# Attention operand stacking: direct SBUF-to-SBUF copies of the split q and k parts, with a repacked row layout for the augmented score operands

A Trainium2 kernel in raw Bass, reviewed for correctness before it was run.

## The reference

~~~python
import numpy as np
import jax
import jax.numpy as jnp
def _softmax(x, axis=-1):
    return jax.nn.softmax(x, axis=axis)
def _gelu(x):
    return jax.nn.gelu(x, approximate=True)
def _silu(x):
    return jax.nn.silu(x)
def _sigmoid(x):
    return jax.nn.sigmoid(x)
def _layernorm(x, axis=-1, eps=1e-05):
    m = jnp.mean(x, axis=axis, keepdims=True)
    v = jnp.var(x, axis=axis, keepdims=True)
    return (x - m) / jnp.sqrt(v + eps)
def _scatter_add(tgt, idx, src, axis=0):
    return tgt.at[idx].add(src)
def _segment_sum(src, seg, n):
    return jax.ops.segment_sum(src, seg, n)
kernel_name = 'mk_macaron_d1_jaxref_r8_9ff5e4'
def setup_inputs(seed: int=0):
    np.random.seed(seed)
    _w = jnp.asarray
    def _L0_attn_setup():
        import jax, jax.numpy as jnp
        import numpy as np
        import math
        D_MODEL = 128
        N_HEADS = 16
        HEAD_DIM = D_MODEL // N_HEADS
        LAMBDA_INIT = 0.8 - 0.6 * math.exp(-0.3 * 0)
        EPS = 1e-06
        def _rope_cache(seq_len, head_dim, dtype):
            half = head_dim // 2
            inv_freq = 1.0 / 10000.0 ** (jnp.arange(half, dtype=jnp.float32) / max(half, 1))
            ang = jnp.arange(seq_len, dtype=jnp.float32)[:, None] * inv_freq[None, :]
            return (jnp.cos(ang).astype(dtype)[None, None], jnp.sin(ang).astype(dtype)[None, None])
        def _apply_rope(x, cos, sin):
            half = x.shape[-1] // 2
            x1, x2 = (x[..., :half], x[..., half:])
            return jnp.concatenate([x1 * cos - x2 * sin, x1 * sin + x2 * cos], axis=-1)
        key = jax.random.key(seed)
        ks = jax.random.split(key, 16)
        B, S, D = (2, 256, D_MODEL)
        s = 0.02
        return {'x': jax.random.normal(ks[0], (B, S, D), jnp.float32), 'Wq': jax.random.normal(ks[1], (2 * D, D), jnp.float32) * s, 'bq': jnp.zeros((2 * D,), jnp.float32), 'Wk': jax.random.normal(ks[2], (2 * D, D), jnp.float32) * s, 'bk': jnp.zeros((2 * D,), jnp.float32), 'Wv': jax.random.normal(ks[3], (D, D), jnp.float32) * s, 'bv': jnp.zeros((D,), jnp.float32), 'Wo': jax.random.normal(ks[4], (D, D), jnp.float32) * s, 'bo': jnp.zeros((D,), jnp.float32), 'head_norm_w': jnp.ones((N_HEADS, HEAD_DIM), jnp.float32), 'lq1': jax.random.normal(ks[5], (N_HEADS, HEAD_DIM), jnp.float32) * 0.1, 'lk1': jax.random.normal(ks[6], (N_HEADS, HEAD_DIM), jnp.float32) * 0.1, 'lq2': jax.random.normal(ks[7], (N_HEADS, HEAD_DIM), jnp.float32) * 0.1, 'lk2': jax.random.normal(ks[8], (N_HEADS, HEAD_DIM), jnp.float32) * 0.1}
    _L0_attn_in = _L0_attn_setup()
    def _L0_ffn_setup():
        import jax, jax.numpy as jnp
        import numpy as np
        DIM = 128
        NUM_EXPERTS = 8
        ACTIVE_EXPERTS = 2
        EXPERT_DIM = 256
        key = jax.random.key(seed)
        k1, k2, k3, k4 = jax.random.split(key, 4)
        x = jax.random.normal(k1, (1, 256, DIM), dtype=jnp.float32)
        gate_w = jax.random.normal(k2, (NUM_EXPERTS, DIM), dtype=jnp.float32) * 0.02
        balance_bias = jnp.zeros((NUM_EXPERTS,), dtype=jnp.float32)
        w1 = jax.random.normal(k3, (NUM_EXPERTS, EXPERT_DIM, DIM), dtype=jnp.float32) * 0.02
        w2 = jax.random.normal(k4, (NUM_EXPERTS, DIM, EXPERT_DIM), dtype=jnp.float32) * 0.02
        return {'x': x, 'gate_w': gate_w, 'balance_bias': balance_bias, 'w1': w1, 'w2': w2}
    _L0_ffn_in = _L0_ffn_setup()
    _d = {'L0_attn_x': _L0_attn_in['x'], 'L0_attn_Wq': _L0_attn_in['Wq'], 'L0_attn_bq': _L0_attn_in['bq'], 'L0_attn_Wk': _L0_attn_in['Wk'], 'L0_attn_bk': _L0_attn_in['bk'], 'L0_attn_Wv': _L0_attn_in['Wv'], 'L0_attn_bv': _L0_attn_in['bv'], 'L0_attn_Wo': _L0_attn_in['Wo'], 'L0_attn_bo': _L0_attn_in['bo'], 'L0_attn_head_norm_w': _L0_attn_in['head_norm_w'], 'L0_attn_lq1': _L0_attn_in['lq1'], 'L0_attn_lk1': _L0_attn_in['lk1'], 'L0_attn_lq2': _L0_attn_in['lq2'], 'L0_attn_lk2': _L0_attn_in['lk2'], 'L0_ffn_gate_w': _L0_ffn_in['gate_w'], 'L0_ffn_balance_bias': _L0_ffn_in['balance_bias'], 'L0_ffn_w1': _L0_ffn_in['w1'], 'L0_ffn_w2': _L0_ffn_in['w2']}
    _x0 = _d['L0_attn_x']
    _d['L0_attn_x'] = jax.random.normal(jax.random.fold_in(jax.random.key(seed), 1), (32, 256, 128), dtype=_x0.dtype)
    del _x0
    return _d
def reference(L0_attn_x, L0_attn_Wq, L0_attn_bq, L0_attn_Wk, L0_attn_bk, L0_attn_Wv, L0_attn_bv, L0_attn_Wo, L0_attn_bo, L0_attn_head_norm_w, L0_attn_lq1, L0_attn_lk1, L0_attn_lq2, L0_attn_lk2, L0_ffn_gate_w, L0_ffn_balance_bias, L0_ffn_w1, L0_ffn_w2):
    def _L0_attn_ref(x, Wq, bq, Wk, bk, Wv, bv, Wo, bo, head_norm_w, lq1, lk1, lq2, lk2):
        import jax, jax.numpy as jnp
        import numpy as np
        import math
        D_MODEL = 128
        N_HEADS = 16
        HEAD_DIM = D_MODEL // N_HEADS
        LAMBDA_INIT = 0.8 - 0.6 * math.exp(-0.3 * 0)
        EPS = 1e-06
        def _rope_cache(seq_len, head_dim, dtype):
            half = head_dim // 2
            inv_freq = 1.0 / 10000.0 ** (jnp.arange(half, dtype=jnp.float32) / max(half, 1))
            ang = jnp.arange(seq_len, dtype=jnp.float32)[:, None] * inv_freq[None, :]
            return (jnp.cos(ang).astype(dtype)[None, None], jnp.sin(ang).astype(dtype)[None, None])
        def _apply_rope(x, cos, sin):
            half = x.shape[-1] // 2
            x1, x2 = (x[..., :half], x[..., half:])
            return jnp.concatenate([x1 * cos - x2 * sin, x1 * sin + x2 * cos], axis=-1)
        B, S, D = x.shape
        H, hd = (N_HEADS, HEAD_DIM)
        dtype = x.dtype
        q = (x @ Wq.T + bq).reshape(B, S, H, 2 * hd).transpose(0, 2, 1, 3)
        k = (x @ Wk.T + bk).reshape(B, S, H, 2 * hd).transpose(0, 2, 1, 3)
        v = (x @ Wv.T + bv).reshape(B, S, H, hd).transpose(0, 2, 1, 3)
        q1, q2 = (q[..., :hd], q[..., hd:])
        k1, k2 = (k[..., :hd], k[..., hd:])
        cos, sin = _rope_cache(S, hd, dtype)
        q1, q2 = (_apply_rope(q1, cos, sin), _apply_rope(q2, cos, sin))
        k1, k2 = (_apply_rope(k1, cos, sin), _apply_rope(k2, cos, sin))
        scale = 1.0 / math.sqrt(hd)
        s1 = jnp.einsum('bhqd,bhkd->bhqk', q1, k1) * scale
        s2 = jnp.einsum('bhqd,bhkd->bhqk', q2, k2) * scale
        causal = jnp.triu(jnp.ones((S, S), bool), k=1)
        neg = jnp.finfo(dtype).min
        s1 = jnp.where(causal, neg, s1)
        s2 = jnp.where(causal, neg, s2)
        a1 = jax.nn.softmax(s1, axis=-1)
        a2 = jax.nn.softmax(s2, axis=-1)
        lam = LAMBDA_INIT + jnp.exp(jnp.sum(lq1 * lk1, -1)) - jnp.exp(jnp.sum(lq2 * lk2, -1))
        attn = a1 - lam.astype(dtype)[None, :, None, None] * a2
        out = jnp.einsum('bhqk,bhkd->bhqd', attn, v)
        rms = jnp.mean(out * out, axis=-1, keepdims=True)
        out = out * jax.lax.rsqrt(rms + EPS)
        out = out * head_norm_w[None, :, None, :]
        out = out * (1.0 - LAMBDA_INIT)
        out = out.transpose(0, 2, 1, 3).reshape(B, S, D)
        return out @ Wo.T + bo
    def _L0_ffn_ref(x, gate_w, balance_bias, w1, w2):
        import jax, jax.numpy as jnp
        import numpy as np
        DIM = 128
        NUM_EXPERTS = 8
        ACTIVE_EXPERTS = 2
        EXPERT_DIM = 256
        B, S, D = x.shape
        T = B * S
        xf = x.reshape(T, D)
        gate_logits = jnp.einsum('td,ed->te', xf, gate_w)
        gate_scores = jax.nn.sigmoid(gate_logits + balance_bias)
        topk_scores, topk_idx = jax.lax.top_k(gate_scores, ACTIVE_EXPERTS)
        topk_scores = topk_scores / (topk_scores.sum(axis=-1, keepdims=True) + 1e-06)
        comb = jnp.zeros((T, NUM_EXPERTS), dtype=x.dtype)
        comb = comb.at[jnp.arange(T)[:, None], topk_idx].add(topk_scores)
        h = jax.nn.silu(jnp.einsum('td,ehd->teh', xf, w1))
        expert_out = jnp.einsum('teh,edh->ted', h, w2)
        out = jnp.einsum('te,ted->td', comb, expert_out)
        return out.reshape(B, S, D)
    x = L0_attn_x
    x = x + 0.5 * _L0_ffn_ref(_layernorm(x, axis=-1), L0_ffn_gate_w, L0_ffn_balance_bias, L0_ffn_w1, L0_ffn_w2)
    x = x + _L0_attn_ref(_layernorm(x, axis=-1), L0_attn_Wq, L0_attn_bq, L0_attn_Wk, L0_attn_bk, L0_attn_Wv, L0_attn_bv, L0_attn_Wo, L0_attn_bo, L0_attn_head_norm_w, L0_attn_lq1, L0_attn_lk1, L0_attn_lq2, L0_attn_lk2)
    x = x + 0.5 * _L0_ffn_ref(_layernorm(x, axis=-1), L0_ffn_gate_w, L0_ffn_balance_bias, L0_ffn_w1, L0_ffn_w2)
    return x
_drawn_inputs = setup_inputs
def setup_inputs(seed=0):
    import zlib
    import numpy as np
    out = dict(_drawn_inputs(seed))
    spreads = {'L0_attn_bq': (0.0, 0.8),
     'L0_attn_bk': (0.0, 0.8),
     'L0_attn_bv': (0.0, 0.1),
     'L0_attn_bo': (0.0, 0.1),
     'L0_attn_head_norm_w': (1.0, 0.2),
     'L0_ffn_balance_bias': (0.0, 2.0)}
    factors = {'L0_attn_Wq': 8.0,
     'L0_attn_Wk': 8.0,
     'L0_attn_lq1': 8.0,
     'L0_attn_lk1': 8.0,
     'L0_attn_lq2': 8.0,
     'L0_attn_lk2': 8.0,
     'L0_ffn_gate_w': 25.721}
    for name, (base, spread) in spreads.items():
        noise = np.random.default_rng([zlib.crc32(name.encode()), seed]).standard_normal(out[name].shape)
        drawn = base * np.exp(spread * noise) if base else spread * noise
        out[name] = jnp.asarray(drawn.astype(out[name].dtype))
    for name, factor in factors.items():
        out[name] = (out[name] * factor).astype(out[name].dtype)
    return out
~~~

## The kernel before

This version passed the check below.

Parts that the change does not touch are left out, as marked.

~~~python
import math
from contextlib import ExitStack
import numpy as np
import concourse.bass as bass
from concourse import mybir
F32 = mybir.dt.float32
F32R = mybir.dt.float32r
BF16 = mybir.dt.bfloat16
U32 = mybir.dt.uint32
ALU = mybir.AluOpType
ACT = mybir.ActivationFunctionType
AX = mybir.AxisListType
P = 128
D = 128
B, S = 32, 256
T = B * S
H, HD = 16, 8
HS = 2 * H
LAMBDA_INIT = 0.8 - 0.6 * math.exp(-0.3 * 0)
RMS_EPS = 1e-6
LN_EPS = 1e-5
SCALE = 1.0 / math.sqrt(HD)
E, EH = 8, 256
MASKED = -1e30
# ... lines 25 to 31 left out
FT = 512
FB = T // FT
FTT = FT // P
HC = E * EH // P
HE = EH // P
NX = 3
NH = 4
NUP = 2
SCALE_LAG, LOW_LAG, DOWN_LAG = 1, 2, 3
POOL_LOW = (3, 4, 5, 6, 7)
PRODUCTS = ((0, 0), (0, 1), (1, 0))
LOW_ROW = 32
class Block:
# ... lines 45 to 50 left out
    def slot(self):
        return self.c % NX
    def uses(self, per=1):
        return self.r * per + (self.c // NX + 1) * per
    def shift(self, n):
# ... lines 56 to 68 left out
def ffn(nc, tag, x_in, x_out, w):
    with ExitStack() as ctx:
        def sb(name, shape, dt=F32):
            return ctx.enter_context(nc.sbuf_tensor(f"{tag}_{name}", shape, dt))
        def ps(name, shape, dt=F32):
            return ctx.enter_context(nc.psum_tensor(f"{tag}_{name}", shape, dt))
        def sem(name):
            return ctx.enter_context(nc.semaphore(f"{tag}_{name}"))
# ... lines 77 to 152 left out
        LN, GATE = 3, 13
        ON_DVE = E - len(POOL_LOW)
        def wait_low(engine, b, e):
# ... lines 156 to 158 left out
            if e in POOL_LOW:
                wait(engine, low_by_pool, b.at(len(POOL_LOW), before + 1))
            else:
                wait(engine, low_by_dve, b.at(ON_DVE, e - before + 1))
        weights = ((gate_w, gate_ws), (w1, w1s), (w2, w2s))
        with nc.Block() as block:
            @block.sync
            def _(sp):
# ... lines 167 to 171 left out
                for name, dst in (("gate_w", gate_w), ("w1", w1), ("w2", w2)):
                    sp.dma_start(dst[:], w[name]).then_inc(weights_in, 16)
                sp.dma_start(gate_b[:], w["gate_b"].partition_broadcast(P)).then_inc(weights_in, 16)
                def body(b):
# ... lines 176 to 185 left out
            def _(pool):
# ... lines 187 to 201 left out
                def ln_rstd(b):
                    wait(pool, ln_step, b.at(LN, 3))
                    nc.gpsimd.tensor_tensor(rstd[:], var_eps[:], minus_half[:], ALU.pow).then_inc(rstd_ready, 1)
                def gate_exp(b, part):
                    wait(pool, z_ready, b.at(1, 1))
                    k = slice(part * FTT // 2, (part + 1) * FTT // 2)
# ... lines 208 to 274 left out
            def _(dve):
                def ln_stats(b):
                    wait(dve, x_in_s[b.slot()], b.uses(16))
                    for t in range(FTT):
                        last = nc.vector.bn_stats(stats[:, t], x[:, b.slot(), t])
# ... lines 280 to 297 left out
                def logits(b):
                    wait(dve, logits_done, b.at(1, 1))
                    nc.vector.scalar_tensor_tensor(out=nz[:], in0=gate_ps[:, 0:FTT * E].rearrange("p (t e) -> p t e", e=E),
                                                   scalar=-1.0, in1=gate_b[:].unsqueeze(1).to_broadcast([P, FTT, E]),
                                                   op0=ALU.mult, op1=ALU.subtract).then_inc(z_ready, 1)
                def gate(b, part):
                    def round_of(n, *operations):
                        wait_apart(dve, gate_step, b.at(GATE, n))
# ... lines 306 to 410 left out
            def _(pe):
# ... lines 412 to 430 left out
                def up_product(b, e):
                    if b.exists():
                        wait(pe, silu_ready, b.at(E, e - NUP + 1))
                        for k in range(HE):
                            col = (HE * e + k) * P
                            for n, (a1, a2) in enumerate(PRODUCTS):
                                last = nc.tensor.matmul(up[:, e % NUP, k], w1s[a1][:, col:col + P], xts[a2][:, b.slot()],
                                                        start=(n == 0), stop=(n == 2))
# ... lines 439 to 446 left out
                def down_product(b, e):
                    if b.exists():
# ... lines 449 to 451 left out
                        for k in range(HE):
                            col = (HE * e + k) * D
                            for n, (a1, a2) in enumerate(PRODUCTS):
                                last = nc.tensor.matmul(y[:], w2s[a1][:, col:col + D], hts[a2][:, e % NH, k],
                                                        start=(e == 0 and k == 0 and n == 0),
# ... lines 457 to 471 left out
                        if e == 2 and ahead.exists():
                            if b.c == -1:
                                pe.wait_ge(split_low, 1)
                            gate_logits(ahead)
                        spread_weight(*b.behind(e, SCALE_LAG))
                        up_product(b, e)
                        if e == 0 and ahead.exists():
                            transpose_x(ahead)
                        if e == 0 and b.exists():
                            transpose_comb(b)
                        down_product(*b.behind(e, DOWN_LAG))
                        if e == 3 and b.shift(-1).exists():
                            transpose_y(b.shift(-1))
                blocks(pe, body)
NSLOT = 3
NP = 12
TERMS = ((0, 0), (0, 1), (0, 2), (1, 0), (1, 1), (2, 0))
ROWS = len(TERMS) * HD
AUG = 52
QB = S // P
NC4 = 4
VW = 32
ORDER = [("XT", 0), ("T", 6), ("QK", 0), ("NM", 0), ("QK", 1), ("S", 0), ("S", 1), ("T", 7), ("T", 8), ("S", 2),
         ("S", 3), ("T", 9), ("S", 4), ("T", 10), ("S", 5), ("T", 11), ("S", 6), ("S", 7), ("T", 0), ("V", 0),
         ("T", 1), ("T", 2), ("NT", 0), ("NT", 1), ("OT", 0), ("S", 8), ("OP", 0), ("S", 9), ("T", 3), ("S", 10),
         ("T", 4), ("S", 11), ("T", 5)]
AFTER = {
    "rotate 0": ("T", 6), "rotate 1": ("T", 7),
    "left 0": ("T", 8), "left 1": ("T", 9), "low 0": ("T", 10), "low 1": ("T", 0),
    "high 0": ("QK", 1), "high 1": ("T", 8), "mid 0": ("T", 9), "mid 1": ("T", 10),
    "weigh 0": ("T", 5), "weigh 1": ("T", 7), "weigh 2": ("T", 11), "weigh 3": ("T", 0),
    "copy 0": ("T", 5), "copy 1": ("T", 7), "copy 2": ("T", 11), "copy 3": ("T", 0),
    "streams": ("T", 4), "ms": ("XT", 0), "rms": ("T", 6), "newton": ("S", 1), "scaled": ("T", 0),
    "stats": ("S", 7), "rstd": ("S", 8), "normalise": ("S", 10),
}
GROUP_OFFSET = (-1, -2, -2, -2)
UNITS = {"XT": 1, "QK": 2, "V": 1, "S": 12, "T": 12, "NT": 2, "OT": 1, "OP": 1, "NM": 1}
# ... lines 509 to 512 left out
class Turn:
    def __init__(self, r, c, looped):
        self.r, self.c, self.looped = r, c, looped
    def runs(self, off):
        return self.looped or 0 <= self.c + off < B
    def at(self, off, per=1, add=0):
        return self.r * (3 * per) + ((self.c + off) * per + add)
    def slot(self, off):
        return (self.c + off) % NSLOT
    def uses(self, off, per=1):
        return self.r * per + ((self.c + off) // NSLOT + 1) * per
def turns(engine, body, first):
    start = 4
    for i in range(first, start):
        body(Turn(0, i, False))
    n = (B - 2 - start) // NSLOT
    with engine.Fori(0, n) as r:
        for k in range(NSLOT):
            body(Turn(r, start + k, True))
    for i in range(start + NSLOT * n, B + 3):
        body(Turn(0, i, False))
def attention(nc, tag, x_in, x_out, w):
    stack_q = nc.dram_tensor(f"{tag}_stack_q", (NSLOT, 2 * HD, len(TERMS), H // 2, 2 * S), BF16).ap()
    stack_k = nc.dram_tensor(f"{tag}_stack_k", (NSLOT, 2 * HD, len(TERMS), H // 2, 2 * S), BF16).ap()
    ones = nc.dram_tensor(f"{tag}_ones", (3, H * S), BF16).ap()
    max_rows = nc.dram_tensor(f"{tag}_max_rows", (NSLOT, 2 * 3 * H, S), BF16).ap()
    with ExitStack() as ctx:
        def sb(name, shape, dt=F32):
            return ctx.enter_context(nc.sbuf_tensor(f"{tag}_{name}", shape, dt))
        def ps(name, shape, dt=F32):
            return ctx.enter_context(nc.psum_tensor(f"{tag}_{name}", shape, dt))
        def sem(name):
            return ctx.enter_context(nc.semaphore(f"{tag}_{name}"))
        wqk = sb("wqk", [P, 2 * NC4, P])
        bqk = sb("bqk", [P, 2 * NC4])
        wv = sb("wv", [P, D])
        bv = sb("bv", [P, D])
        wo = sb("wo", [P, D])
        bo = sb("bo", [P, D])
        rope = sb("rope", [P, 2, S])
        norm_w = sb("norm_w", [P, D])
        lam_in = sb("lam_in", [P, 4, D])
# ... lines 555 to 562 left out
        minus_half = sb("minus_half", [P, QB])
        x = sb("x", [P, NSLOT, QB, D])
        xr = sb("xr", [P, NSLOT, QB, D])
        xrb = sb("xrb", [P, QB, D])
        xo = sb("xo", [P, NSLOT, QB, D])
        stats = sb("stats", [P, QB, 6])
        mean_var = sb("mean_var", [P, QB, 2])
# ... lines 570 to 575 left out
        left = sb("left", [P, 2, 2 * S])
        parts = sb("parts", [P, 2, 3, 2 * S], BF16)
        qs = sb("qs", [2 * AUG, NSLOT, H, S], BF16)
        kd = sb("kd", [2 * AUG, NSLOT, 2, H, S], BF16)
        v = sb("v", [P, NSLOT, QB, H, VW])
        nmax = sb("nmax", [P, QB, HS])
        nmax_left = sb("nmax_left", [P, QB, HS])
# ... lines 583 to 587 left out
        rsum_w = sb("rsum_w", [P, QB, HS])
        o_w = sb("o_w", [P, QB, HS, HD])
        o = sb("o", [P, QB, H, HD])
        o_sq = sb("o_sq", [P, QB, H, HD])
        ms = sb("ms", [P, QB * H])
        ms_eps = sb("ms_eps", [P, QB * H])
# ... lines 594 to 597 left out
        rrms = sb("rrms", [P, QB * H])
        o_n = sb("o_n", [P, QB, H, HD])
        o_f = sb("o_f", [P, QB, D])
        of_t = sb("of_t", [P, S])
        ring = ps("ring", [P, 3, 1024])
        o_ps = ps("o_ps", [P, 2, 2, S])
        weights_in = sem("weights_in")
        ones_out = sem("ones_out")
        rows_in = sem("rows_in")
        setup = sem("setup")
        dve_setup = sem("dve_setup")
        lam_ready = sem("lam_ready")
        lam_sums = sem("lam_sums")
        lam_step = sem("lam_step")
        ms_ready = sem("ms_ready")
        x_in_s = [sem(f"x_in{k}") for k in range(NSLOT)]
        xr_in = [sem(f"xr_in{k}") for k in range(NSLOT)]
        stored = sem("stored")
        stack_out = sem("stack_out")
        stack_in = [sem(f"stack_in{k}") for k in range(NSLOT)]
        max_out = sem("max_out")
        max_in = sem("max_in")
        ln_step = sem("ln_step")
        rstd_ready = sem("rstd_ready")
        xn_ready = sem("xn_ready")
        pe = {kind: sem(f"{kind}_computed") for kind in UNITS}
        read = {kind: sem(f"{kind}_read") for kind in UNITS}
        qk_ready = sem("qk_ready")
        hi_ready = sem("hi_ready")
        left_step = sem("left_step")
        mid_ready = sem("mid_ready")
        max_step = sem("max_step")
        masked = sem("masked")
        prob_ready = sem("prob_ready")
        pv_done = sem("pv_done")
        o_copied = sem("o_copied")
        norm_step = sem("norm_step")
        rms_step = sem("rms_step")
        pool_norm = sem("pool_norm")
        NORM = 11
        def wait_unit(engine, turn, kind, n):
            wait(engine, pe[kind], turn.at(offset(kind, n), UNITS[kind], n + 1))
        with nc.Block() as block:
            @block.sync
            def _(sp):
                def load_x(turn):
                    wait_apart(sp, xn_ready, turn.at(2 - NSLOT, 1, 1))
                    sp.dma_start(x[:, turn.slot(2)], x_in[bass.ds(turn.at(2, S), S), :]
                                 .rearrange("(t p) d -> p t d", p=P)).then_inc(x_in_s[turn.slot(2)], 16)
                load_x(Turn(0, -2, False))
                for name, dst in (("wqk", wqk), ("bqk", bqk), ("wv", wv), ("wo", wo), ("rope", rope)):
                    sp.dma_start(dst[:], w[name]).then_inc(weights_in, 16)
                for name, dst in (("bv", bv), ("bo", bo), ("norm_w", norm_w)):
                    sp.dma_start(dst[:], w[name].partition_broadcast(P)).then_inc(weights_in, 16)
                for n, name in enumerate(("lq1", "lk1", "lq2", "lk2")):
                    sp.dma_start(lam_in[:, n], w[name].partition_broadcast(P)).then_inc(weights_in, 16)
                sp.wait_ge(dve_setup, 1)
                sp.dma_start(ones.rearrange("r n -> (r n)").rearrange("(p n) -> p n", p=16), one_rows[:]).then_inc(ones_out, 16)
                sp.wait_ge(ones_out, 16)
                sp.wait_ge(dve_setup, 5)
                for k in range(NSLOT):
                    for s in range(2):
                        sp.dma_start(kd[s * AUG + ROWS:s * AUG + ROWS + 3, k, s].rearrange("r h q -> r (h q)"),
                                     ones).then_inc(rows_in, 16)
                def body(turn):
                    if turn.runs(2) and not (turn.c == -2 and not turn.looped):
                        load_x(turn)
                    if turn.runs(-3):
                        wait_apart(sp, read["OP"], turn.at(-4, 1, 1))
                        sp.dma_start(xr[:, turn.slot(-3)], x_in[bass.ds(turn.at(-3, S), S), :]
                                     .rearrange("(t p) d -> p t d", p=P)).then_inc(xr_in[turn.slot(-3)], 16)
                    if turn.runs(-1):
                        k = turn.slot(-1)
                        wait_apart(sp, read["NM"], turn.at(-1, 1, 1))
                        sp.dma_start(max_rows[k], nmax_t[:]).then_inc(max_out, 16)
                        wait_apart(sp, max_out, turn.at(-1, 16, 16))
                        for s in range(2):
                            sp.dma_start(qs[s * AUG + ROWS:s * AUG + ROWS + 3, k], max_rows[k, 3 * H * s:3 * H * (s + 1)]
                                         .rearrange("(r h) q -> r h q", r=3)).then_inc(max_in, 16)
                    if turn.runs(1):
                        k = turn.slot(1)
                        for n, dst in ((0, stack_q), (1, stack_k)):
                            wait_apart(sp, left_step, turn.at(1, 4, 3 + n))
                            for term, part in enumerate(t[n] for t in TERMS):
                                sp.dma_start(dst[k, :, term], parts[:, n, part]).then_inc(stack_out, 16)
                        wait_apart(sp, stack_out, turn.at(1, 16 * 2 * len(TERMS), 16 * 2 * len(TERMS)))
                        sp.wait_ge(rows_in, 16 * 2 * NSLOT)
                        wait_apart(sp, pe["T"], turn.at(1 - NSLOT, 12, 12))
                        for s in range(2):
                            rows = slice(s * AUG, s * AUG + ROWS)
                            sp.dma_start(qs[rows, k].rearrange("r h q -> r (h q)"), stack_q[k, s * HD:(s + 1) * HD]
                                         .rearrange("d t pp f -> (d t) (pp f)")).then_inc(stack_in[k], 16)
                            sp.dma_start(kd[rows, k, s].rearrange("r h q -> r (h q)"), stack_k[k, s * HD:(s + 1) * HD]
                                         .rearrange("d t pp f -> (d t) (pp f)")).then_inc(stack_in[k], 16)
                    if turn.runs(-3):
                        wait_apart(sp, read["OP"], turn.at(-3, 1, 1))
                        wait_apart(sp, stored, turn.at(-3, 16))
                        sp.dma_start(x_out[bass.ds(turn.at(-3, S), S), :].rearrange("(t p) d -> p t d", p=P),
                                     xo[:, turn.slot(-3)]).then_inc(stored, 16)
                turns(sp, body, -1)
                sp.wait_ge(stored, 16 * B)
            @block.gpsimd
            def _(pool):
                nc.gpsimd.memset(ident[:], 0.0)
                nc.gpsimd.memset(mask[:], 0.0)
                nc.gpsimd.memset(minus_half[:], -0.5).then_inc(setup, 1)
                pool.wait_ge(setup, 1)
                nc.gpsimd.affine_select(out=ident[:], in_=ident[:], compare_op=ALU.not_equal, fill=1.0,
                                        base=0, pattern=[[-1, P]], channel_multiplier=1)
                nc.gpsimd.affine_select(out=mask[:], in_=mask[:], compare_op=ALU.is_ge, fill=MASKED,
                                        base=0, pattern=[[0, 2], [-1, P]], channel_multiplier=1).then_inc(setup, 1)
                def ln_rstd(turn):
                    wait(pool, ln_step, turn.at(2, 3, 3))
                    nc.gpsimd.tensor_tensor(rstd[:], var_eps[:], minus_half[:], ALU.pow).then_inc(rstd_ready, 1)
                def low_part(turn, n, what):
                    if not turn.runs(1):
                        return
                    if what == "rotate":
                        wait(pool, read["QK"], turn.at(1, 2, n + 1))
                        wait(pool, left_step, turn.at(0, 4, n + 1))
                        nc.gpsimd.tensor_tensor(qk[:, n], turned[:, n, 0], turned[:, n, 1], ALU.add).then_inc(qk_ready, 1)
                    elif what == "left":
                        wait(pool, hi_ready, turn.at(1, 2, n + 1))
                        nc.gpsimd.tensor_tensor(left[:, n], qk[:, n], parts[:, n, 0], ALU.subtract).then_inc(left_step, 1)
                    else:
                        wait(pool, mid_ready, turn.at(1, 2, n + 1))
                        nc.gpsimd.tensor_tensor(parts[:, n, 2], left[:, n], parts[:, n, 1],
                                                ALU.subtract).then_inc(left_step, 1)
                def causal(turn, u):
                    wait_apart(pool, prob_ready, turn.at(offset("T", u), 12, u + 1))
# ... lines 728 to 740 left out
                def scaled(turn):
                    wait(pool, norm_step, turn.at(-3, NORM, NORM))
                    nc.gpsimd.tensor_tensor(o_n[:].rearrange("p b h d -> p (b h) d"), o[:].rearrange("p b h d -> p (b h) d"),
                                            rrms[:].unsqueeze(2).to_broadcast([P, QB * H, HD]), ALU.mult).then_inc(pool_norm, 1)
                    wait(pool, pool_norm, turn.at(-3, 5, 3))
                    wait(pool, pe["OT"], turn.at(-4, 1, 1))
                    nc.gpsimd.tensor_tensor(o_f[:], o_n[:].rearrange("p b h d -> p b (h d)"),
                                            norm_w[:].unsqueeze(1).to_broadcast([P, QB, D]), ALU.mult).then_inc(pool_norm, 1)
                    wait(pool, xr_in[turn.slot(-3)], turn.uses(-3, 16))
                    wait(pool, read["OP"], turn.at(-4, 1, 1))
                    nc.gpsimd.tensor_tensor(xrb[:], xr[:, turn.slot(-3)], bo[:].unsqueeze(1).to_broadcast([P, QB, D]),
# ... lines 752 to 754 left out
                def body(turn):
                    for kind, u in ORDER:
                        if kind == "T" and turn.runs(offset(kind, u)):
                            causal(turn, u)
                        for n in range(2):
                            for what in ("rotate", "left", "low"):
                                if (kind, u) == AFTER[f"{what} {n}"]:
                                    low_part(turn, n, what)
                        if (kind, u) == AFTER["scaled"] and turn.runs(-3):
                            scaled(turn)
                        if (kind, u) == AFTER["streams"] and turn.runs(-2):
                            streams(turn)
                        if (kind, u) == AFTER["rstd"] and turn.runs(2):
                            ln_rstd(turn)
                ln_rstd(Turn(0, -2, False))
                turns(pool, body, -1)
            @block.scalar
            def _(act):
                act.wait_ge(dve_setup, 3)
                nc.scalar.activation(ln_ms[:], y0[:], ACT.Ln).then_inc(lam_ready, 1)
                act.wait_ge(lam_sums, 1)
                nc.scalar.activation(lam_exp[:], lam_sum[:], ACT.Exp).then_inc(lam_ready, 1)
                def body(turn):
                    for kind, u in ORDER:
                        if kind == "XT" and turn.runs(1):
                            wait_unit(act, turn, kind, u)
                            wait(act, pe["V"], turn.at(0, 1, 1))
                            nc.scalar.activation(xt[:], ring[:, ORDER.index((kind, u)) % 3, 0:S],
                                                 ACT.Copy).then_inc(read["XT"], 1)
                        if kind == "T" and turn.runs(offset(kind, u)):
                            wait_unit(act, turn, kind, u)
                            wait(act, pv_done, turn.at(offset(kind, u), 4, (u - NP) // 3 + 1))
                            nc.scalar.activation(prob[:, u % NP], ring[:, ORDER.index((kind, u)) % 3], ACT.Exp,
                                                 scale=SCALE).then_inc(prob_ready, 1)
                        for n in range(2):
                            if (kind, u) == AFTER[f"high {n}"] and turn.runs(1):
                                wait(act, qk_ready, turn.at(1, 2, n + 1))
                                wait(act, stack_out, turn.at(0, 16 * 2 * len(TERMS), 16 * 2 * len(TERMS)))
                                nc.scalar.activation(parts[:, n, 0], qk[:, n], ACT.Copy).then_inc(hi_ready, 1)
                            if (kind, u) == AFTER[f"mid {n}"] and turn.runs(1):
                                wait(act, left_step, turn.at(1, 4, n + 1))
                                nc.scalar.activation(parts[:, n, 1], left[:, n], ACT.Copy).then_inc(mid_ready, 1)
                        for g in range(4):
                            if (kind, u) == AFTER[f"copy {g}"] and turn.runs(GROUP_OFFSET[g]):
                                o_copy(turn, GROUP_OFFSET[g], g)
                        if (kind, u) == AFTER["rms"] and turn.runs(-3):
                            wait(act, norm_step, turn.at(-3, NORM, 7))
                            nc.scalar.activation(ln_ms[:], ms_eps[:], ACT.Ln).then_inc(rms_step, 1)
                            wait(act, rms_step, turn.at(-3, 2, 1))
                            nc.scalar.activation(y0[:], ln_ms[:], ACT.Exp, scale=-0.5).then_inc(rms_step, 1)
                        if kind == "OT" and turn.runs(-3):
                            wait_unit(act, turn, kind, u)
                            wait(act, pe["OP"], turn.at(-4, 1, 1))
                            nc.scalar.activation(of_t[:], ring[:, ORDER.index((kind, u)) % 3, 0:S],
                                                 ACT.Copy).then_inc(read["OT"], 1)
                        if kind == "NM" and turn.runs(-1):
                            wait_unit(act, turn, kind, u)
                            wait(act, max_out, turn.at(-2, 16, 16))
# ... lines 813 to 820 left out
            def _(dve):
                nc.vector.memset(one_rows[:], 1.0).then_inc(dve_setup, 1)
                nc.vector.memset(qs[:].bitcast(U32), 0).then_inc(dve_setup, 1)
                nc.vector.memset(y0[:], 1.0).then_inc(dve_setup, 1)
                nc.vector.memset(v[:], 0.0).then_inc(dve_setup, 1)
                nc.vector.memset(kd[:].bitcast(U32), 0).then_inc(dve_setup, 1)
                dve.wait_ge(dve_setup, 4)
                nc.vector.memset(v[:, :, :, :, HD:HD + 1], 1.0).then_inc(dve_setup, 1)
                dve.wait_ge(setup, 2)
                nc.vector.tensor_copy(ident16[:], ident[:]).then_inc(dve_setup, 1)
# ... lines 831 to 834 left out
                dve.wait_ge(lam_step, 1)
                nc.vector.tensor_reduce(lam_sum[:], lam_prod[:].rearrange("p n (h d) -> p n h d", d=HD), AX.X,
                                        ALU.add).then_inc(lam_sums, 1)
                nc.vector.memset(stream_w[:, :, 0], 1.0)
# ... lines 839 to 843 left out
                def ln_stats(turn):
                    wait(dve, x_in_s[turn.slot(2)], turn.uses(2, 16))
                    for t in range(QB):
                        last = nc.vector.bn_stats(stats[:, t], x[:, turn.slot(2), t])
# ... lines 848 to 861 left out
                def body(turn):
# ... lines 863 to 865 left out
                    for pos, (kind, u) in enumerate(ORDER):
# ... lines 867 to 879 left out
                        elif kind == "V":
                            wait_unit(dve, turn, kind, u)
                            wait(dve, pv_done, turn.at(1 - NSLOT, 4, 4))
                            for t in range(QB):
                                last = nc.vector.tensor_tensor(
# ... lines 885 to 930 left out
                        if (kind, u) == ("S", 11) and turn.runs(0):
                            def part(instruction, n):
                                instruction.then_inc(max_step, 1)
                                wait(dve, max_step, turn.at(0, 4, n))
                            def rows(n):
                                return nmax_parts[:, :, :, n].rearrange("p b s h -> p b h s")
                            def flat(t):
# ... lines 938 to 942 left out
                            part(nc.vector.tensor_copy(rows(1), flat(nmax_left)), 3)
                            nc.vector.tensor_tensor(rows(2), flat(nmax_left), rows(1), ALU.subtract).then_inc(max_step, 1)
                first = Turn(0, -2, False)
                ln_stats(first)
# ... lines 947 to 949 left out
            def _(te):
                te.wait_ge(dve_setup, 7)
                te.wait_ge(weights_in, 16 * 12)
                def free(turn, pos):
                    back = pos - 3
                    c = turn.c
                    while True:
                        if back < 0:
                            back, c = back + len(ORDER), c - 1
                        if not turn.looped and c < -1:
                            return
                        kind, u = ORDER[back]
                        before = Turn(turn.r, c, turn.looped)
                        if before.runs(offset(kind, u)):
                            break
                        back -= 3
                    if kind == "T":
                        wait(te, prob_ready, before.at(offset(kind, u), 12, u + 1))
                    elif kind == "NT":
                        wait(te, norm_step, before.at(offset(kind, u), NORM, 3 * u + 3))
                    else:
                        wait(te, read[kind], before.at(offset(kind, u), UNITS[kind], u + 1))
                def mm(out, lhs, rhs, start=True, stop=True):
                    return nc.tensor.matmul(out, lhs, rhs, start=start, stop=stop)
                def weigh(turn, off, g):
                    wait(te, masked, turn.at(off, 12, 3 * g + 3))
                    wait(te, o_copied, turn.at(off, 4, g - 1))
                    k = turn.slot(off)
                    for j in range(2):
# ... lines 979 to 986 left out
                def body(turn):
                    for pos, (kind, u) in enumerate(ORDER):
                        buf = ring[:, pos % 3]
                        if turn.runs(offset(kind, u)):
                            free(turn, pos)
                            if kind == "XT":
                                wait(te, xn_ready, turn.at(1, 1, 1))
                                for t in range(QB):
                                    last = nc.tensor.transpose(buf[:, t * P:(t + 1) * P], xn[:, t], ident[:])
                            elif kind == "QK":
                                wait(te, read["XT"], turn.at(1, 1, 1))
                                for n in range(4):
                                    last = mm(buf[:, n * S:(n + 1) * S], wqk[:, 4 * u + n], xt[:])
                            elif kind == "V":
                                for t in range(QB):
                                    last = mm(buf[:, t * D:(t + 1) * D], xt[:, t * P:(t + 1) * P], wv[:])
                            elif kind == "S":
                                k = turn.slot(0)
                                if u == 0:
                                    wait(te, stack_in[k], turn.uses(0, 64))
                                b, h0, width = (0, 4 * u, P) if u < 4 else (1, 2 * (u - 4), S)
                                for n in range(1024 // (2 * width)):
                                    out = buf[:, n * 2 * width:(n + 1) * 2 * width].rearrange("q (s k) -> q s k", s=2)
                                    mm(out, qs[:, k, h0 + n, b * P:(b + 1) * P], kd[:, k, :, h0 + n, 0:width], stop=False)
                                    last = mm(out[:, :, b * P:(b + 1) * P], ident16[:], mask[:], start=False)
                            elif kind == "T":
                                k = turn.slot(offset(kind, u))
                                if u == 0:
                                    wait(te, max_in, turn.at(-1, 32, 32))
                                g, n = divmod(u, 3)
                                for i in range(8 if n == 2 else 4):
                                    hs = 8 * g + (i if n == 2 else 4 * n + i)
                                    b = 1 if n == 2 else 0
                                    q0 = b * P
                                    last = mm(buf[:, i * (S - q0):(i + 1) * (S - q0)],
                                              kd[:, k, hs % 2, hs // 2, b * P:(b + 1) * P], qs[:, k, hs // 2, q0:S])
                            elif kind == "NT":
                                wait(te, o_copied, turn.at(-2, 4, 4))
                                for n in range(8):
                                    last = nc.tensor.transpose(buf[:, n * P:(n + 1) * P],
                                                               o_t[:, n // 2, n % 2, u * P:(u + 1) * P], ident[:])
                            elif kind == "OT":
                                wait(te, pool_norm, turn.at(-3, 5, 4))
                                for t in range(QB):
                                    last = nc.tensor.transpose(buf[:, t * P:(t + 1) * P], o_f[:, t], ident[:])
                            elif kind == "OP":
                                wait(te, read["OT"], turn.at(-3, 1, 1))
                                for t in range(QB):
                                    last = mm(buf[:, t * D:(t + 1) * D], of_t[:, t * P:(t + 1) * P], wo[:])
                            elif kind == "NM":
                                wait(te, max_step, turn.at(-1, 4, 4))
                                for b in range(QB):
                                    last = nc.tensor.transpose(
# ... lines 1040 to 1042 left out
                        for g in range(4):
                            if (kind, u) == AFTER[f"weigh {g}"] and turn.runs(GROUP_OFFSET[g]):
                                weigh(turn, GROUP_OFFSET[g], g)
                turns(te, body, -1)
def layout(L0_attn_x, L0_attn_Wq, L0_attn_bq, L0_attn_Wk, L0_attn_bk, L0_attn_Wv, L0_attn_bv, L0_attn_Wo, L0_attn_bo,
           L0_attn_head_norm_w, L0_attn_lq1, L0_attn_lk1, L0_attn_lq2, L0_attn_lk2, L0_ffn_gate_w,
           L0_ffn_balance_bias, L0_ffn_w1, L0_ffn_w2):
    c = np.ascontiguousarray
    order = np.array([[[[(2 * pp + ch) * 2 * HD + s * HD + d for pp in range(H // 2)] for d in range(HD)]
                       for s in range(2)] for ch in range(2)]).reshape(2, P)
    partner = np.where(order % HD < HD // 2, order + HD // 2, order - HD // 2)
    rows = np.stack([order, partner])
    wqk = np.stack([L0_attn_Wq[rows], L0_attn_Wk[rows]])
    bqk = np.stack([L0_attn_bq[rows], L0_attn_bk[rows]])
    half = HD // 2
    freq = np.float32(1.0) / np.power(np.float32(10000.0), np.arange(half, dtype=np.float32) / np.float32(half))
    angle = (np.arange(S, dtype=np.float32)[None, :] * freq[:, None]).astype(np.float64)
    d = order[0] % HD
    cos = np.cos(angle)[d % half]
    sin = np.sin(angle)[d % half] * np.where(d < half, -1.0, 1.0)[:, None]
# ... lines 1063 to 1079 left out
def build(nc, a, out):
    x1 = nc.dram_tensor("x1", (T, D), F32).ap()
    x2 = nc.dram_tensor("x2", (T, D), F32).ap()
# ... lines 1083 to 1085 left out
def kernel(**inputs):
# ... lines 1087 to 1091 left out
    aps = {n: nc.dram_tensor(n, a.shape, mybir.dt.from_np(a.dtype), kind="ExternalInput").ap()
           for n, a in arrays.items()}
    out = nc.dram_tensor("out", (T, D), F32, kind="ExternalOutput").ap()
# ... lines 1095 to 1098 left out
~~~

## The change

The attention stage splits q and k into bf16 parts and stacks six part products per head dimension along the contraction rows of `qs` and `kd`. This version drops the DRAM bounce through `stack_q` and `stack_k` and copies each part from `parts` straight to every sixth row of the destination. Both halves' product rows now fill rows 0 to 95 and all six max/ones rows follow at 96 to 101, so the maxima arrive in one DMA per batch item. The semaphore counts of `stack_in` and `max_in` follow the new number of copies, and `parts` is now released by `stack_in` instead of `stack_out`.

~~~diff
--- before.py
+++ after.py
@@ -486,9 +486,9 @@
 NSLOT = 3
 NP = 12
 TERMS = ((0, 0), (0, 1), (0, 2), (1, 0), (1, 1), (2, 0))
 ROWS = len(TERMS) * HD
-AUG = 52
+AUG = 51
 QB = S // P
 NC4 = 4
 VW = 32
 ORDER = [("XT", 0), ("T", 6), ("QK", 0), ("NM", 0), ("QK", 1), ("S", 0), ("S", 1), ("T", 7), ("T", 8), ("S", 2),
@@ -531,10 +531,8 @@
             body(Turn(r, start + k, True))
     for i in range(start + NSLOT * n, B + 3):
         body(Turn(0, i, False))
 def attention(nc, tag, x_in, x_out, w):
-    stack_q = nc.dram_tensor(f"{tag}_stack_q", (NSLOT, 2 * HD, len(TERMS), H // 2, 2 * S), BF16).ap()
-    stack_k = nc.dram_tensor(f"{tag}_stack_k", (NSLOT, 2 * HD, len(TERMS), H // 2, 2 * S), BF16).ap()
     ones = nc.dram_tensor(f"{tag}_ones", (3, H * S), BF16).ap()
     max_rows = nc.dram_tensor(f"{tag}_max_rows", (NSLOT, 2 * 3 * H, S), BF16).ap()
     with ExitStack() as ctx:
         def sb(name, shape, dt=F32):
@@ -612,9 +610,8 @@
         ms_ready = sem("ms_ready")
         x_in_s = [sem(f"x_in{k}") for k in range(NSLOT)]
         xr_in = [sem(f"xr_in{k}") for k in range(NSLOT)]
         stored = sem("stored")
-        stack_out = sem("stack_out")
         stack_in = [sem(f"stack_in{k}") for k in range(NSLOT)]
         max_out = sem("max_out")
         max_in = sem("max_in")
         ln_step = sem("ln_step")
@@ -656,9 +653,9 @@
                 sp.wait_ge(ones_out, 16)
                 sp.wait_ge(dve_setup, 5)
                 for k in range(NSLOT):
                     for s in range(2):
-                        sp.dma_start(kd[s * AUG + ROWS:s * AUG + ROWS + 3, k, s].rearrange("r h q -> r (h q)"),
+                        sp.dma_start(kd[2 * ROWS + 3 * s:2 * ROWS + 3 * (s + 1), k, s].rearrange("r h q -> r (h q)"),
                                      ones).then_inc(rows_in, 16)
                 def body(turn):
                     if turn.runs(2) and not (turn.c == -2 and not turn.looped):
                         load_x(turn)
@@ -670,26 +667,24 @@
                         k = turn.slot(-1)
                         wait_apart(sp, read["NM"], turn.at(-1, 1, 1))
                         sp.dma_start(max_rows[k], nmax_t[:]).then_inc(max_out, 16)
                         wait_apart(sp, max_out, turn.at(-1, 16, 16))
-                        for s in range(2):
-                            sp.dma_start(qs[s * AUG + ROWS:s * AUG + ROWS + 3, k], max_rows[k, 3 * H * s:3 * H * (s + 1)]
-                                         .rearrange("(r h) q -> r h q", r=3)).then_inc(max_in, 16)
+                        sp.dma_start(qs[2 * ROWS:2 * AUG, k], max_rows[k].rearrange("(r h) q -> r h q", h=H)
+                                     ).then_inc(max_in, 16)
                     if turn.runs(1):
                         k = turn.slot(1)
-                        for n, dst in ((0, stack_q), (1, stack_k)):
-                            wait_apart(sp, left_step, turn.at(1, 4, 3 + n))
-                            for term, part in enumerate(t[n] for t in TERMS):
-                                sp.dma_start(dst[k, :, term], parts[:, n, part]).then_inc(stack_out, 16)
-                        wait_apart(sp, stack_out, turn.at(1, 16 * 2 * len(TERMS), 16 * 2 * len(TERMS)))
-                        sp.wait_ge(rows_in, 16 * 2 * NSLOT)
                         wait_apart(sp, pe["T"], turn.at(1 - NSLOT, 12, 12))
+                        wait_apart(sp, left_step, turn.at(1, 4, 3))
+                        for term, (part, _) in enumerate(TERMS):
+                            rows = slice(term, 2 * ROWS, len(TERMS))
+                            sp.dma_start(qs[rows, k].rearrange("r (pp c) q -> r pp (c q)", c=2),
+                                         parts[:, 0, part]).then_inc(stack_in[k], 16)
+                        wait_apart(sp, left_step, turn.at(1, 4, 4))
                         for s in range(2):
-                            rows = slice(s * AUG, s * AUG + ROWS)
-                            sp.dma_start(qs[rows, k].rearrange("r h q -> r (h q)"), stack_q[k, s * HD:(s + 1) * HD]
-                                         .rearrange("d t pp f -> (d t) (pp f)")).then_inc(stack_in[k], 16)
-                            sp.dma_start(kd[rows, k, s].rearrange("r h q -> r (h q)"), stack_k[k, s * HD:(s + 1) * HD]
-                                         .rearrange("d t pp f -> (d t) (pp f)")).then_inc(stack_in[k], 16)
+                            for term, (_, part) in enumerate(TERMS):
+                                rows = slice(s * ROWS + term, (s + 1) * ROWS, len(TERMS))
+                                sp.dma_start(kd[rows, k, s].rearrange("r (pp c) q -> r pp (c q)", c=2),
+                                             parts[s * P // 2:(s + 1) * P // 2, 1, part]).then_inc(stack_in[k], 16)
                     if turn.runs(-3):
                         wait_apart(sp, read["OP"], turn.at(-3, 1, 1))
                         wait_apart(sp, stored, turn.at(-3, 16))
                         sp.dma_start(x_out[bass.ds(turn.at(-3, S), S), :].rearrange("(t p) d -> p t d", p=P),
@@ -788,9 +783,10 @@
                                                  scale=SCALE).then_inc(prob_ready, 1)
                         for n in range(2):
                             if (kind, u) == AFTER[f"high {n}"] and turn.runs(1):
                                 wait(act, qk_ready, turn.at(1, 2, n + 1))
-                                wait(act, stack_out, turn.at(0, 16 * 2 * len(TERMS), 16 * 2 * len(TERMS)))
+                                if turn.runs(0):
+                                    wait(act, stack_in[turn.slot(0)], turn.uses(0, 16 * 3 * len(TERMS)))
                                 nc.scalar.activation(parts[:, n, 0], qk[:, n], ACT.Copy).then_inc(hi_ready, 1)
                             if (kind, u) == AFTER[f"mid {n}"] and turn.runs(1):
                                 wait(act, left_step, turn.at(1, 4, n + 1))
                                 nc.scalar.activation(parts[:, n, 1], left[:, n], ACT.Copy).then_inc(mid_ready, 1)
@@ -1002,18 +998,18 @@
                                     last = mm(buf[:, t * D:(t + 1) * D], xt[:, t * P:(t + 1) * P], wv[:])
                             elif kind == "S":
                                 k = turn.slot(0)
                                 if u == 0:
-                                    wait(te, stack_in[k], turn.uses(0, 64))
+                                    wait(te, stack_in[k], turn.uses(0, 16 * 3 * len(TERMS)))
                                 b, h0, width = (0, 4 * u, P) if u < 4 else (1, 2 * (u - 4), S)
                                 for n in range(1024 // (2 * width)):
                                     out = buf[:, n * 2 * width:(n + 1) * 2 * width].rearrange("q (s k) -> q s k", s=2)
                                     mm(out, qs[:, k, h0 + n, b * P:(b + 1) * P], kd[:, k, :, h0 + n, 0:width], stop=False)
                                     last = mm(out[:, :, b * P:(b + 1) * P], ident16[:], mask[:], start=False)
                             elif kind == "T":
                                 k = turn.slot(offset(kind, u))
                                 if u == 0:
-                                    wait(te, max_in, turn.at(-1, 32, 32))
+                                    wait(te, max_in, turn.at(-1, 16, 16))
                                 g, n = divmod(u, 3)
                                 for i in range(8 if n == 2 else 4):
                                     hs = 8 * g + (i if n == 2 else 4 * n + i)
                                     b = 1 if n == 2 else 0
~~~

## The check

The check is the build for the chip, then a run in the instruction-level simulator with its race detector on. The run must end, and the outputs must be finite and agree with the reference within bounds. The ways it can end:

A. it passes
B. a data race: two accesses to the same memory (SBUF, PSUM or DRAM) that nothing orders, a PSUM bank conflict among them
C. a semaphore race: a wait that different increments can meet, or an increment or clear that is not ordered with a wait and can change what the wait sees
D. deadlock or hang: instructions wait on each other for ever, whether the build finds the cycle, the simulator stops, or the run times out
E. NaN or inf turns up in an output or on the way
F. wrong values: finite, but they differ from the reference by more than the check allows
G. a read of memory that was never written or still holds another tile's data, or an access out of bounds
H. the build refuses the kernel: no space, an operand or instruction that the hardware rules do not allow, or a check of the builder such as low-precision accumulation
I. the chip stops the program with an error

## The review, before the run

**Ones rows of `kd` (least trusted).** Six setup DMAs write `kd[2 * ROWS + 3 * s:2 * ROWS + 3 * (s + 1), k, s]` and increment `rows_in`. The old body ran `sp.wait_ge(rows_in, 16 * 2 * NSLOT)` before issuing the stack copies. PE's wait on `stack_in[k]` therefore also covered the ones rows.

The change deletes that wait and adds none. In the code shown, `rows_in` is now incremented to 96 and never waited on. PE starts with `te.wait_ge(dve_setup, 7)` and `te.wait_ge(weights_in, 16 * 12)`. At S 0 it waits for `stack_in[k]`, which counts other DMAs. The S matmul then reads `kd[:, k, :, h0 + n, 0:width]`, all 102 rows including 96 to 101, and T reads them too.

The only remaining link is that both sets of copies are issued from SP. The Trainium skill's DMA page says a shared queue does not order completions and that the completion semaphore is the ordering available. In simulated time the ones should land long before turn 0, so values would probably be right. No wait on `rows_in` now stands between the write and the read, in any of the three slots. The pass case needs a detector that credits the order of the SP queue in some way.

**Interleaved rows.** The six q copies write rows `slice(term, 2 * ROWS, 6)`, 16 rows each and disjoint. They fly together with no wait between them. Exact footprints do not overlap; a detector using bounding boxes would report these as well.

**Layout.** Partition p of `parts` is s\*64 + d\*8 + pp, and the free axis is (c q). The destination row is term + 6\*(8s + d), viewed as [16, 8, 512], and the source is [128, 512]. The walk order matches. The old DRAM store already paired these two shapes, so the builder accepts the mismatch. For k, 64 partitions go to 8 rows in block s, and term 5 of s=1 ends at row 95.

**Max rows.** `max_rows[k]` is ordered (s r h). Splitting by `h=H` gives six rows 3s + r, which match the ones rows at 96 + 3s + r.

**Counts.** There are 6 q and 12 k copies, 18 × 16 = 288 per item, equal to `16 * 3 * len(TERMS)` in both waits. `max_in` has one DMA per item, matching `turn.at(-1, 16, 16)`.

**Reuse of `parts`.** ACT waits for `stack_in[turn.slot(0)]` before writing `parts[:, n, 0]`. The mid write follows in ACT order, and the pool's low write follows through `mid_ready`. Item 0 has no previous reader, and `if turn.runs(0)` skips the wait there.

**Readiness of `parts`.** The `left_step` increments run left 0, left 1, low 0, low 1. Waiting for 3 covers all q parts and 4 covers all k parts.

**Reuse of `qs` and `kd`.** SP waits for `pe["T"]` at `turn.at(1 - NSLOT, 12, 12)` before overwriting the slot; T 11 is the last reader. The next increments of `stack_in[k]` come after that wait, so they cannot satisfy an earlier count.

**Deadlock.** The `pe["T"]` wait moved ahead of the `left_step` waits within SP. T 11 of the current turn depends on nothing SP issues after it. ACT's high 0 needs copies from SP's previous turn, which do not need ACT's current turn.

**Initialisation.** DVE zeroes `qs` and `kd`. `sp.wait_ge(dve_setup, 5)` still precedes every write to them. Each of the 102 rows is either zeroed or written, so no NaN arises.

**Legality.** A partition step of 6 on dim 0 of a DMA destination is new here. The contiguity rule for dim 0 that the skill pages state concerns compute engines, so some risk of refusal remains. Matmul over 102 rows is legal, and SBUF use per partition is unchanged.

**Numerics.** The same products are summed and only zero rows were dropped.

A 0.19, B 0.68, C 0.02, D 0.01, E 0.01, F 0.02, G 0.01, H 0.05, I 0.01

Forecast: B

## The result

The version failed with a semaphore race.

~~~text
SemaphoreRace: The program ends on core 0 but no engine of the core is ordered after these semaphore increments. Wait for each on core 0 before the program ends (a plain Pool drain also waits for Pool's own DMAs):
  semaphore $136 att_rows_in: SP (I-4323) (incremented it to 16), SP (I-4324) (incremented it to 32), SP (I-4325) (incremented it to 48), 2 more, and last SP (I-4328) (incremented it to 96)
~~~

## The repair

A later version passed the same check. Against the failing version:

~~~diff
--- before.py
+++ after.py
@@ -667,18 +667,19 @@
                         k = turn.slot(-1)
                         wait_apart(sp, read["NM"], turn.at(-1, 1, 1))
                         sp.dma_start(max_rows[k], nmax_t[:]).then_inc(max_out, 16)
                         wait_apart(sp, max_out, turn.at(-1, 16, 16))
                         sp.dma_start(qs[2 * ROWS:2 * AUG, k], max_rows[k].rearrange("(r h) q -> r h q", h=H)
                                      ).then_inc(max_in, 16)
                     if turn.runs(1):
                         k = turn.slot(1)
                         wait_apart(sp, pe["T"], turn.at(1 - NSLOT, 12, 12))
+                        sp.wait_ge(rows_in, 16 * 2 * NSLOT)
                         wait_apart(sp, left_step, turn.at(1, 4, 3))
                         for term, (part, _) in enumerate(TERMS):
                             rows = slice(term, 2 * ROWS, len(TERMS))
                             sp.dma_start(qs[rows, k].rearrange("r (pp c) q -> r pp (c q)", c=2),
                                          parts[:, 0, part]).then_inc(stack_in[k], 16)
                         wait_apart(sp, left_step, turn.at(1, 4, 4))
                         for s in range(2):
                             for term, (_, part) in enumerate(TERMS):
                                 rows = slice(s * ROWS + term, (s + 1) * ROWS, len(TERMS))
~~~

## Why

**The fault.** Six setup DMAs fill the ones rows of `kd`: `for k in range(NSLOT):` times `for s in range(2):`, each with `.then_inc(rows_in, 16)`. That takes `rows_in` to 6 × 16 = 96.

Before the change one line waited for that value: `sp.wait_ge(rows_in, 16 * 2 * NSLOT)`, in SP's `turn.runs(1)` block ahead of the copies into `qs` and `kd`. The change rewrote that block and dropped the line together with the block's `stack_out` wait. The increments stayed and no wait on `rows_in` remained.

**How the message arises.** The tool names `att_rows_in` and SP instructions I-4323, I-4324, I-4325, two more and I-4328. That is six, reaching 16, 32, 48 and finally 96, which matches the six DMAs exactly. It says the program ends and no engine of the core is ordered after these increments.

SP issues the stack copies later, and PE and ACT do wait on `stack_in`. The tool still reports the earlier increments as unordered, so it does not take the completion of these later SP DMAs as proof that the earlier increments have landed. This agrees with the Trainium skill's page on DMA bandwidth and descriptors: completion is not first-in-first-out per issuing engine, and the ordering available is the completion semaphore.

**The repair.** One line is added: `sp.wait_ge(rows_in, 16 * 2 * NSLOT)`, after the `pe["T"]` wait and before the first copies into `qs`. SP's body starts at turn -1, where `turn.runs(1)` holds because -1 + 1 = 0. So SP waits for 96 before it issues the first stack copy.

From there the chain is: ones rows landed, SP passes, the stack copies raise `stack_in[k]`, PE passes `wait(te, stack_in[k], turn.uses(0, 16 * 3 * len(TERMS)))` and reads `kd`. No printed line clears `rows_in`, so on later turns the wait is already met.

This is a cure and not a silencing. It orders the increments, and it also puts a wait on `rows_in` back between the writes of the ones rows and the matmuls that read them. A wait on `rows_in` placed only after `turns(sp, body, -1)` should answer the message but would leave no wait on `rows_in` ahead of that read (not run).

**Not involved.** The repair touches nothing else. The version with it passed, and it keeps `AUG = 51`, the six-row step in the partition slices, the single `max_in` DMA, the count of 288 per item on `stack_in`, and the new release of `parts`.

**Not settled.** The output shows one report. Whether the detector would also have reported the write and read of the `kd` ones rows as a data race is not shown, nor whether this check runs before or after the memory checks. The numerical result of the failing version is not shown either.

## On a chip

By the Trainium skill's DMA page, a later DMA's completion does not in general prove that an earlier one has landed; if the ones rows of `kd` still held the zeros of the memset, the max rows of `qs` would add nothing to those scores. The six copies are issued well before the first score matmul, and the same page says that a DMA engine's semaphore increment lands after that engine's earlier writes, so harm is unlikely in practice; this rests on the skill page and the code, and no chip run is shown.

## The review in hindsight

The review found the cause and its exact line: the change "deletes that wait and adds none", and "`rows_in` is now incremented to 96 and never waited on". It then chose B at 0.68 and gave C only 0.02.

The step that went wrong was reading the orphaned semaphore purely as a missing order on `kd`. It did not ask whether the increments themselves are a fault when no engine waits on them, although C names "an increment or clear that is not ordered with a wait". The review's own sentence on `rows_in` already held the evidence for C. The kernel also gave a hint: SP ends with `sp.wait_ge(stored, 16 * B)`, so the increments of `stored` are closed by a wait before the program ends, and `rows_in` had none left.

The review made passing depend on a detector that credits the order of the SP queue; the message shows that it does not do so for these increments. The places cleared as safe, and the smaller doubts about bounding boxes and the partition step of 6, are closed, as far as this check goes, by the repaired version passing with those lines unchanged.

## What to carry to other kernels

When a change removes a staging step, list every semaphore whose wait stood in the removed block and check that each one still incremented has a wait left. A wait that looks like part of the old path may have been the only order for an unrelated setup DMA. A DMA semaphore whose increments no engine is ordered after when the program ends can fail this check by itself (the message grants a plain Pool drain for Pool's own DMAs). Put the wait back before the first dependent work, because a later DMA on the same queue does not in general stand for an earlier one's increments.
